# A change to a kernel

A Trainium2 kernel in Tile for eight cores. Each change is traced through the code before it is run; then its result is given, and at the end why.

## The inputs

From the reference program:

~~~python
kernel_name = 'mk_sandwich_d2_jaxref_r8_b8299c'
~~~

The reference program's inputs, by name, type and shape, before any split over the cores:

~~~text
L0_attn_hidden_states: bfloat16 [1, 1024, 512]
L0_attn_Wq: bfloat16 [4096, 512]
L0_attn_bq: bfloat16 [4096]
L0_attn_Wk: bfloat16 [1024, 512]
L0_attn_bk: bfloat16 [1024]
L0_attn_Wv: bfloat16 [1024, 512]
L0_attn_bv: bfloat16 [1024]
L0_attn_Wo: bfloat16 [512, 4096]
L0_attn_M: bfloat16 [8, 128, 128]
L0_attn_z: bfloat16 [8, 128]
L0_ffn_ln_w: bfloat16 [512]
L0_ffn_gate_w: bfloat16 [1792, 512]
L0_ffn_up_w: bfloat16 [1792, 512]
L0_ffn_down_w: bfloat16 [512, 1792]
L1_attn_Wqkv: bfloat16 [512, 544]
L1_attn_Wo: bfloat16 [512, 512]
L1_ffn_base_W: bfloat16 [512, 512]
L1_ffn_gate_W: bfloat16 [28, 512]
L1_ffn_lora_A: bfloat16 [28, 8, 512]
L1_ffn_lora_B: bfloat16 [28, 512, 8]
~~~

## The kernel

This version passes the check below.

~~~python
import ml_dtypes
import numpy as np
import concourse.bass as bass
from concourse import mybir
BF = mybir.dt.bfloat16
F32 = mybir.dt.float32
ALU = mybir.AluOpType
ACTF = mybir.ActivationFunctionType
ALL8 = ("core_a", "core_b", "hbm")
GROUPS = [list(range(8))]
NEG = -1.0e30
def input_shard_spec():
    return {
        "L0_attn_Wo": (None, ALL8),
        "L0_attn_M": (ALL8, None, None),
        "L0_ffn_gate_w": (ALL8, None),
        "L0_ffn_up_w": (ALL8, None),
        "L0_ffn_down_w": (ALL8, None),
    }
def _bf(a):
    return np.asarray(a, np.float32).astype(ml_dtypes.bfloat16)
def _split(a, n):
    parts, rest = [], np.asarray(a, np.float64)
    for _ in range(n):
        p = _bf(rest)
        parts.append(p)
        rest = rest - p.astype(np.float64)
    return parts
def _slopes():
    base = 2.0 ** (-(2.0 ** (-(5 - 3))))
    return (base ** np.arange(1, 33, dtype=np.float64)).astype(np.float32).astype(np.float64)
def _per_core_table():
    t = np.zeros((8, 128, 1280), np.float32)
    sl = _slopes()
    i = np.arange(128)
    for c in range(8):
        for g in range(4):
            p0 = 32 * g
            for j in range(8):
                s = sl[4 * j + g]
                s_hi, s_lo = (float(v) for v in _split(s, 2))
                cols = slice(128 * j, 128 * j + 128)
                t[c, p0 + 16, cols] = s_hi
                t[c, p0 + 17, cols] = s_hi
                t[c, p0 + 18, cols] = s_lo
                t[c, p0 + 19, cols] = s_lo
                for n, part in enumerate(_split(-s * (c + 8.0 * i), 3)):
                    t[c, p0 + 20 + n, cols] = part.astype(np.float32)
            hi = 128.0 * (i // 16)
            lo = 8.0 * (i % 16) + c
            t[c, p0 + 16, 1024:1152] = hi
            t[c, p0 + 17, 1024:1152] = lo
            t[c, p0 + 18, 1024:1152] = hi
            t[c, p0 + 19, 1024:1152] = lo
            t[c, p0 + 20 : p0 + 24, 1024:1152] = 1.0
            for a in range(16):
                for r in range(8):
                    for b in range(16):
                        ok = b < a or (b == a and r <= c)
                        t[c, p0 + a, 1152 + 16 * r + b] = 0.0 if ok else NEG
        t[c, 16, 1152:1280] = NEG
    return _bf(t)
SAFE = (70.0 * 4.0 / 512.0) ** 2
def _common_table():
    t = np.zeros((128, 180), np.float32)
    t[:, 0:128] = np.eye(128)
    for e in range(8):
        t[24 + e, 128 + e] = 1.0
        t[32 + 24 + e, 128 + 8 + e] = 1.0
    t[20, 128 + 16] = 1.0
    for g in range(4):
        for a in range(16):
            t[32 * g + a, 160 + a] = 1.0
            t[32 * g + a, 176 + g] = 1.0
    return _bf(t)
def _guard_table():
    t = np.zeros((128, 368), np.float32)
    for h in range(8):
        t[16 * h : 16 * h + 16, 16 * h : 16 * h + 16] = 1.0
    for a in range(16):
        t[a, 128 + 112 + a] = 1.0
    t[16, 128 : 128 + 112] = 1.0
    return _bf(t)
def kernel(tc, ins, outs):
    nc = tc.nc
    pid = nc.sync.partition_id()
    core_tab = nc.inline_tensor(_per_core_table(), name="core_tab")
    comm_tab = nc.inline_tensor(_common_table(), name="comm_tab")
    slot_tab = nc.inline_tensor(np.tile(np.arange(28, dtype=np.float32), (128, 1)), name="slot_tab")
    guard_tab = nc.inline_tensor(_guard_table(), name="guard_tab")
    sync_dep = mybir.DependencyInfo(mybir.DependencyClass.Sync, mybir.DependencyReason.DATA)
    with (
        tc.sbuf_pool(name="w", bufs=1) as w,
        tc.sbuf_pool(name="act", bufs=1) as a,
        tc.sbuf_pool(name="rot", bufs=2) as rot,
        tc.sbuf_pool(name="small", bufs=2) as small,
    ):
        mw_g = w.tile([128, 8, 512], BF, name="mw_g")
        gu_g = [w.tile([128, 8, 896], BF, name=f"gu_g{h}") for h in range(2)]
        d_g = [w.tile([112, 8, 512], BF, name=f"d_g{h}") for h in range(2)]
        k_all = a.tile([128, 8, 128], BF, name="k_all")
        y_all = a.tile([128, 8, 512], BF, name="y_all")
        shared = [mw_g[:], gu_g[0][:], gu_g[1][:], d_g[0][:], d_g[1][:], k_all[:], y_all[:]]
        with tc.collective(replica_groups=GROUPS, shared_outs=shared, sems=7) as cc:
            waiting = []
            def send(n, in_):
                out = shared[n]
                inc = cc.remote_dma_broadcast_einops(out, in_, remote_sem=cc.sems[n], repeat="R p f -> S p R f")
                waiting.append((n, inc, out))
            def arrive():
                for n, inc, out in waiting:
                    cc.wait_inc(cc.sems[n], inc, acquire=[out])
                waiting.clear()
            with tc.manual_schedule(engines={mybir.EngineType.PE, mybir.EngineType.Activation}):
                _body(nc, tc, ins, outs, pid, core_tab, comm_tab, slot_tab, guard_tab, sync_dep, w, a, rot, small, cc, send, arrive, mw_g, gu_g, d_g, k_all, y_all)
def _body(nc, tc, ins, outs, pid, core_tab, comm_tab, slot_tab, guard_tab, sync_dep, w, a, rot, small, cc, send, arrive, mw_g, gu_g, d_g, k_all, y_all):
    ones = w.tile([128, 128], BF, name="ones")
    nc.vector.memset(ones[:], 1.0)
    comm = w.tile([128, 180], BF, name="comm")
    nc.sync.dma_start(out=comm[:], in_=comm_tab[:, :])
    ident = comm[:, 0:128]
    vsel = comm[:, 128:160]
    msel = comm[:, 160:176]
    x_bf = a.tile([128, 512], BF, name="x_bf")
    xv = ins["L0_attn_hidden_states"][0, :, :].rearrange("(i c) h -> i c h", c=8)
    nc.sync.dma_start(out=x_bf[:].unsqueeze(1), in_=xv[:, bass.ds(pid, 1), :])
    wo_n = w.tile([128, 4, 512], BF, name="wo_n")
    wo_v = ins["L0_attn_Wo"][:, :].rearrange("(a p) f -> p a f", p=128)
    nc.scalar.dma_start(out=wo_n[:], in_=wo_v)
    m_n = w.tile([128, 128], BF, name="m_n")
    nc.scalar.dma_start(out=m_n[:], in_=ins["L0_attn_M"][0, :, :])
    wq_n = w.tile([128, 8, 512], BF, name="wq_n")
    wq_v = ins["L0_attn_Wq"][:, :].rearrange("(h g d) f -> d h g f", h=8, g=4)[:, :, 0, :]
    for q in range(2):
        nc.sync.dma_start(out=wq_n[:, 2 * q : 2 * q + 2], in_=wq_v[:, 2 * q : 2 * q + 2])
    lnw_n = w.tile([4, 128], BF, name="lnw_n")
    nc.scalar.dma_start(out=lnw_n[:], in_=ins["L0_ffn_ln_w"][:].rearrange("(k p) -> k p", p=128))
    z_n = w.tile([8, 128], BF, name="z_n")
    nc.scalar.dma_start(out=z_n[:], in_=ins["L0_attn_z"][:, :])
    bq_n = w.tile([128, 8, 128], BF, name="bq_n")
    row0 = w.tile([128, 128], BF, name="row0")
    nc.vector.memset(row0[:], 0.0)
    nc.vector.memset(row0[0:1, :], 1.0)
    nc.vector.memset(bq_n[:], 0.0)
    nc.scalar.dma_start(out=bq_n[0:1], in_=ins["L0_attn_bq"][:].rearrange("(one h g d) -> one h g d", one=1, h=8, g=4)[:, :, 0, :])
    gate_n = w.tile([112, 2, 512], BF, name="gate_n")
    nc.sync.dma_start(out=gate_n[:], in_=ins["L0_ffn_gate_w"][:, :].rearrange("(a p) f -> p a f", p=112))
    up_n = w.tile([112, 2, 512], BF, name="up_n")
    nc.sync.dma_start(out=up_n[:], in_=ins["L0_ffn_up_w"][:, :].rearrange("(a p) f -> p a f", p=112))
    for q in range(2, 4):
        nc.sync.dma_start(out=wq_n[:, 2 * q : 2 * q + 2], in_=wq_v[:, 2 * q : 2 * q + 2])
    down_n = w.tile([64, 1792], BF, name="down_n")
    nc.sync.dma_start(out=down_n[:], in_=ins["L0_ffn_down_w"][:, :])
    nc.scalar.preload_act_table_set("natural_log_exp_and_others")
    eps5 = w.tile([128, 1], F32, name="eps5")
    nc.vector.memset(eps5[:], 1e-5)
    eps10 = w.tile([128, 1], F32, name="eps10")
    nc.vector.memset(eps10[:], 1e-10)
    wq_p = w.tile([128, 4, 8, 128], BF, name="wq_p")
    nc.vector.memset(wq_p[:], 0.0)
    wkv_p = w.tile([128, 4, 128], BF, name="wkv_p")
    nc.vector.memset(wkv_p[:], 0.0)
    la_t = w.tile([128, 4, 288], BF, name="la_t")
    nc.vector.memset(la_t[:], 0.0)
    gt = small.tile([128, 32], F32, name="gt", bufs=1)
    nc.vector.memset(gt[:], 0.0)
    def moments(src, scale=1.0, eps=None):
        st = small.tile([128, 6], F32, name="st", tag="st")
        nc.vector.bn_stats(st[:], src)
        mv = small.tile([128, 2], F32, name="mv", tag="mv", bufs=8)
        nc.vector.bn_aggr(mv[:], st[:])
        lv = small.tile([128, 1], F32, name="lv", tag="lv")
        nc.scalar.activation(lv[:], mv[:, 1:2], ACTF.Ln, scale=scale, bias=(eps5 if eps is None else eps)[:])
        r = small.tile([128, 1], F32, name="r", tag="rstd", bufs=8)
        nc.scalar.activation(r[:], lv[:], ACTF.Exp, scale=-0.5)
        return mv, r
    def normalised(src, mv, scale):
        xn = rot.tile([128, 512], BF, name="xn", tag="xn")
        nc.vector.tensor_scalar(out=xn[:], in0=src, scalar1=mv[:, 0:1], scalar2=scale, op0=ALU.subtract, op1=ALU.mult)
        return xn
    def to_hidden_major(bank, xn, name):
        pt = bank(BF)[:, 0:512].rearrange("p (k t) -> p k t", k=4)
        for k in range(4):
            nc.tensor.transpose(pt[:, k, :], xn[:, 128 * k : 128 * k + 128], ident)
        xt = a.tile([128, 4, 128], BF, name=name, tag="xnT", bufs=2)
        nc.vector.tensor_copy(xt[:], pt)
        return xt
    def banks(pool):
        def bank(dt):
            t = pool.tile([128, 512 if dt == F32 else 1024], dt, name="bk", tag="bk", bufs=7)
            return t[:]
        return bank
    x1 = a.tile([128, 512], F32, name="x1")
    x2 = a.tile([128, 512], F32, name="x2")
    x3 = a.tile([128, 512], F32, name="x3")
    k_own = a.tile([128, 128], BF, name="k_own")
    k_blk = a.tile([128, 8, 128], BF, name="k_blk")
    q_aug = a.tile([128, 8, 128], BF, name="q_aug")
    v_aug = a.tile([128, 8, 32], BF, name="v_aug")
    base_t = w.tile([128, 4, 512], BF, name="base_t")
    lb_p = w.tile([128, 2, 512], BF, name="lb_p")
    with tc.psum_pool(name="ps0", bufs=1) as ps:
        bank = banks(ps)
        scratch = ps.tile([128, 512], F32, name="scratch", bufs=1)
        def warm(n, rhs=None):
            for _ in range(n):
                nc.tensor.matmul(scratch[:], lhsT=ones[:], rhs=wqt[:, 0, :] if rhs is None else rhs, start=True, stop=True)
        warm(7, ones[:].unsqueeze(1).broadcast_to([128, 4, 128]))
        def late_load(queue, out, in_, behind=-2):
            ld = queue.dma_start(out=out, in_=in_)
            tc.add_manual_dep(ld.ins, cc.triggers[behind].ins.name, sync_dep, reason="behind the gathers")
        mv1, r1 = moments(x_bf[:])
        xn1 = normalised(x_bf[:], mv1, r1[:])
        p_wo = bank(F32)
        for ob in range(4):
            for g in range(4):
                nc.tensor.matmul(
                    p_wo[:, 128 * ob : 128 * ob + 128],
                    lhsT=wo_n[:, ob, 128 * g : 128 * g + 128],
                    rhs=ident,
                    start=(g == 0),
                    stop=(g == 3),
                )
        p_m = bank(BF)[:, 0:128]
        nc.tensor.transpose(p_m, m_n[:], ident)
        m_t = w.tile([128, 128], BF, name="m_t")
        nc.vector.tensor_copy(m_t[:], p_m)
        weff = w.tile([128, 512], BF, name="weff")
        nc.scalar.copy(weff[:], p_wo)
        x1t = to_hidden_major(bank, xn1, "x1t")
        p_l = bank(BF)
        nc.tensor.transpose(p_l[:, 0:4], lnw_n[:], ident[0:4, 0:4])
        nc.tensor.transpose(p_l[:, 4:12], z_n[:], ident[0:8, 0:8])
        lnw = w.tile([128, 12], BF, name="lnw")
        nc.vector.tensor_copy(lnw[:], p_l[:, 0:12])
        z_t = lnw[:, 4:12]
        gu_t = [w.tile([128, 2, 4, 112], BF, name=f"gu_t{h}") for h in range(2)]
        d_t = w.tile([112, 2, 8, 64], BF, name="d_t")
        wqt = w.tile([128, 8, 512], BF, name="wqt")
        def prepare_wq(h, engine):
            p_q = bank(BF)[:, 0:512]
            for k in range(4):
                nc.tensor.transpose(p_q[:, 128 * k : 128 * k + 128], wq_n[:, h, 128 * k : 128 * k + 128], ident)
            (nc.scalar.copy if engine else nc.vector.tensor_copy)(wqt[:, h, :], p_q)
        def transpose_gate_up(h):
            p_ts = []
            for src in (gate_n, up_n):
                p_t = bank(BF)[:, 0:512].rearrange("p (k t) -> p k t", k=4)
                p_ts.append(p_t)
                for k in range(4):
                    nc.tensor.transpose(p_t[:, k, 0:112], src[:, h, 128 * k : 128 * k + 128], ident[0:112, 0:112])
            return p_ts
        def send_gate_up(h, p_ts):
            for s, p_t in enumerate(p_ts):
                nc.vector.tensor_tensor(
                    out=gu_t[h][:, s], in0=p_t[:, :, 0:112], in1=lnw[:, 0:4].unsqueeze(2).broadcast_to([128, 4, 112]), op=ALU.mult
                )
            send(1 + h, gu_t[h][:].rearrange("p s k f -> p (s k f)"))
        def query(half):
            p_qt = bank(F32).rearrange("p (h t) -> p h t", h=4)
            for hh in range(4):
                h = 4 * half + hh
                for k in range(4):
                    nc.tensor.matmul(p_qt[:, hh, :], lhsT=wqt[:, h, 128 * k : 128 * k + 128], rhs=x1t[:, k, :], start=(k == 0), stop=False)
                nc.tensor.matmul(p_qt[:, hh, :], lhsT=bq_n[:, h, :], rhs=row0[:], start=False, stop=True)
            return p_qt
        prepare_wq(0, 0)
        p_mw = bank(F32)
        nc.tensor.matmul(p_mw, lhsT=m_t[:], rhs=weff[:], start=True, stop=True)
        mw = w.tile([128, 512], BF, name="mw")
        nc.scalar.copy(mw[:], p_mw)
        send(0, mw[:])
        wqkv_n = w.tile([128, 4, 544], BF, name="wqkv_n")
        late_load(nc.sync, wqkv_n[:], ins["L1_attn_Wqkv"][:, :].rearrange("(k p) f -> p k f", p=128), 0)
        guard = w.tile([128, 368], BF, name="guard")
        late_load(nc.sync, guard[:], guard_tab[:, :], 0)
        prepare_wq(1, 1)
        prepare_wq(2, 0)
        prepare_wq(3, 1)
        send_gate_up(0, transpose_gate_up(0))
        p_qt = [query(0)]
        for h in range(4, 8):
            prepare_wq(h, h == 5)
        p_qt.append(query(1))
        p_gu = transpose_gate_up(1)
        def elu(half):
            mn = rot.tile([128, 4, 128], F32, name="mn", tag="f", bufs=6)
            nc.scalar.activation(mn[:], p_qt[half], ACTF.Relu, scale=-1.0)
            ex = rot.tile([128, 4, 128], F32, name="ex", tag="f", bufs=6)
            nc.scalar.activation(ex[:], mn[:], ACTF.Exp, scale=-1.0)
            sg = rot.tile([128, 4, 128], BF, name="sg", tag="sg")
            nc.vector.scalar_tensor_tensor(out=sg[:], in0=p_qt[half], scalar=0.0, in1=ex[:], op0=ALU.max, op1=ALU.add)
            return sg
        def inverse(half, sg, engine):
            p_den = bank(F32)
            for hh in range(4):
                h = 4 * half + hh
                nc.tensor.matmul(p_den[:, hh : hh + 1], lhsT=sg[:, hh, :], rhs=z_t[:, h : h + 1], start=True, stop=True)
            de = small.tile([128, 4], F32, name="de", tag="de")
            nc.vector.tensor_scalar(out=de[:], in0=p_den[:, 0:4], scalar1=1e-6, scalar2=None, op0=ALU.add)
            rd = small.tile([128, 4], F32, name="rd", tag="rd")
            nc.vector.reciprocal(rd[:], de[:])
            diag = rot.tile([128, 4, 128], BF, name="diag", tag="diag")
            engine.tensor_tensor(
                out=diag[:],
                in0=ident.unsqueeze(1).broadcast_to([128, 4, 128]),
                in1=rd[:].unsqueeze(2).broadcast_to([128, 4, 128]),
                op=ALU.mult,
            )
            return diag
        def divided(sg, diag):
            p_rb = bank(F32)
            nc.tensor.matmul(p_rb, lhsT=ones[:], rhs=diag[:].rearrange("p h t -> p (h t)"), start=True, stop=True)
            sd = rot.tile([128, 4, 128], BF, name="sd", tag="sd")
            nc.vector.tensor_tensor(out=sd[:], in0=sg[:], in1=p_rb.rearrange("p (h t) -> p h t", h=4), op=ALU.mult)
            return sd
        sgs = [elu(0), elu(1)]
        diags = [inverse(0, sgs[0], nc.gpsimd)]
        p_ds = []
        for h in range(2):
            p_t = bank(BF)[0:112, 0:512].rearrange("p (r o) -> p r o", r=8)
            for r in range(8):
                o = 224 * r + 112 * h
                nc.tensor.transpose(p_t[:, r, :], down_n[:, o : o + 112], ident[0:64, 0:64])
            p_ds.append(p_t)
        diags.append(inverse(1, sgs[1], nc.vector))
        sds = [divided(sgs[n], diags[n]) for n in range(2)]
        send_gate_up(1, p_gu)
        for h in range(2):
            nc.scalar.mul(d_t[:, h], p_ds[h], 0.5)
            send(3 + h, d_t[:, h].rearrange("p r o -> p (r o)"))
        arrive()
        p_out = bank(F32)
        for h in range(8):
            nc.tensor.matmul(p_out, lhsT=sds[h // 4][:, h % 4, :], rhs=mw_g[:, h, :], start=(h == 0), stop=(h == 7))
        ctab = w.tile([128, 1280], BF, name="ctab")
        late_load(nc.sync, ctab[:].unsqueeze(0).rearrange("o p f -> p o f"), core_tab[:, :, :].rearrange("c p f -> p c f")[:, bass.ds(pid, 1), :])
        base_n = w.tile([128, 4, 512], BF, name="base_n")
        late_load(nc.sync, base_n[:], ins["L1_ffn_base_W"][:, :].rearrange("(a p) f -> p a f", p=128))
        la_n = w.tile([112, 2, 512], BF, name="la_n")
        late_load(nc.sync, la_n[:], ins["L1_ffn_lora_A"][:, :, :].rearrange("(h e) r d -> (e r) h d", h=2))
        lb_n = w.tile([28, 4096], BF, name="lb_n")
        late_load(nc.sync, lb_n[:], ins["L1_ffn_lora_B"][:, :, :].rearrange("e o r -> e (o r)"))
        gw_n = w.tile([28, 512], BF, name="gw_n")
        late_load(nc.sync, gw_n[:], ins["L1_ffn_gate_W"][:, :])
        wo1 = w.tile([128, 4, 512], BF, name="wo1")
        late_load(nc.sync, wo1[:], ins["L1_attn_Wo"][:, :].rearrange("(k p) o -> p k o", p=128))
        sl28 = w.tile([128, 28], F32, name="sl28")
        late_load(nc.sync, sl28[:], slot_tab[:, :])
        warm(5)
        p_gram = bank(F32)
        for m in range(4):
            for k in range(4):
                part = wqkv_n[:, k, 128 * m : 128 * m + 128]
                nc.tensor.matmul(p_gram[:, 128 * m : 128 * m + 128], lhsT=part, rhs=part, start=(k == 0), stop=(k == 3))
        p_gram_k = bank(F32)
        for k in range(4):
            part = wqkv_n[:, k, 512:528]
            nc.tensor.matmul(p_gram_k[0:16, 0:16], lhsT=part, rhs=part, start=(k == 0), stop=(k == 3))
        gram = w.tile([128, 4, 128], F32, name="gram")
        gram_k = w.tile([16, 16], F32, name="gram_k")
        sums = w.tile([128, 6], F32, name="sums")
        nc.vector.memset(sums[:], 0.0)
        warm(4)
        mva, ra = moments(p_out)
        nc.vector.scalar_tensor_tensor(out=x1[:], in0=p_out, scalar=ra[:], in1=x_bf[:], op0=ALU.mult, op1=ALU.add)
        off = small.tile([128, 1], F32, name="off", tag="off", bufs=4)
        nc.gpsimd.tensor_scalar(out=off[:], in0=mva[:, 0:1], scalar1=ra[:], scalar2=None, op0=ALU.mult)
        mvb, rb = moments(x1[:], scale=1.0 + 1e-5, eps=eps10)
        nc.scalar.preload_act_table_set("exp_and_others")
        nc.scalar.copy(gram[:].rearrange("p m f -> p (m f)"), p_gram)
        nc.scalar.copy(gram_k[:], p_gram_k[0:16, 0:16])
        xn2 = normalised(x1[:], mvb, rb[:])
        x2t = to_hidden_major(bank, xn2, "x2t")
        p_out = bank(F32)
        groups = [(h, rg) for h in range(2) for rg in range(2)]
        hidden = {}
        for n in range(5):
            if n < 4:
                h, rg = groups[n]
                pg = bank(F32)[0:112, :]
                pu = bank(F32)[0:112, :]
                for s, dst in enumerate((pg, pu)):
                    for rr in range(4):
                        for k in range(4):
                            o = s * 448 + k * 112
                            nc.tensor.matmul(
                                dst[:, 128 * rr : 128 * rr + 128],
                                lhsT=gu_g[h][:, 4 * rg + rr, o : o + 112],
                                rhs=x2t[:, k, :],
                                start=(k == 0),
                                stop=(k == 3),
                            )
                th = rot.tile([112, 512], F32, name="th", tag="f", bufs=6)
                nc.scalar.activation(th[:], pg, ACTF.Tanh, scale=0.5)
                gl = rot.tile([112, 512], F32, name="gl", tag="f", bufs=6)
                nc.vector.scalar_tensor_tensor(out=gl[:], in0=th[:], scalar=1.0, in1=pg, op0=ALU.add, op1=ALU.mult)
                hT = rot.tile([112, 4, 128], BF, name="hT", tag="hT")
                nc.vector.tensor_tensor(out=hT[:].rearrange("p r t -> p (r t)"), in0=gl[:], in1=pu, op=ALU.mult)
                hidden[n] = hT
            if n == 0:
                nc.vector.tensor_tensor(out=gram[:], in0=gram[:], in1=guard[:, 0:128].unsqueeze(1).broadcast_to([128, 4, 128]), op=ALU.mult)
                nc.vector.tensor_reduce(out=sums[:, 0:4], in_=gram[:], axis=mybir.AxisListType.X, op=ALU.add, apply_absolute_value=True)
                nc.vector.tensor_reduce(out=sums[0:16, 5:6], in_=gram_k[:], axis=mybir.AxisListType.X, op=ALU.add, apply_absolute_value=True)
                nc.vector.tensor_reduce(out=sums[:, 4:5], in_=sums[:, 0:4], axis=mybir.AxisListType.X, op=ALU.max)
                most = small.tile([128, 2], BF, name="most")
                nc.vector.tensor_scalar(out=most[:], in0=sums[:, 4:6], scalar1=1.01, scalar2=None, op0=ALU.mult)
            if n == 1:
                p_most = bank(BF)
                for n in range(2):
                    nc.tensor.transpose(p_most[0:1, 128 * n : 128 * n + 128], most[:, n : n + 1], ident)
                tops = small.tile([1, 2], F32, name="tops")
                nc.vector.tensor_reduce(
                    out=tops[:], in_=p_most[0:1, 0:256].rearrange("p (n f) -> p n f", n=2), axis=mybir.AxisListType.X, op=ALU.max
                )
                top = small.tile([1, 1], F32, name="top")
                nc.vector.tensor_tensor(out=top[:], in0=tops[:, 0:1], in1=tops[:, 1:2], op=ALU.mult)
                safe = small.tile([1, 1], mybir.dt.int32, name="safe")
                nc.vector.tensor_scalar(out=safe[:], in0=top[:], scalar1=SAFE, scalar2=None, op0=ALU.is_le)
            if n >= 1:
                h, rg = groups[n - 1]
                for rr in range(4):
                    r = 4 * rg + rr
                    nc.tensor.matmul(
                        p_out,
                        lhsT=hidden[n - 1][:, rr, :],
                        rhs=d_g[h][:, :, 64 * r : 64 * r + 64],
                        start=(n == 1 and rr == 0),
                        stop=(n == 4 and rr == 3),
                    )
        nc.scalar.preload_act_table_set("natural_log_exp_and_others")
        expert_psum = {}
        def expert_weights(n):
            expert_psum[n] = bank(F32 if n >= 8 else BF)
            if n < 4:
                for ob in range(4):
                    nc.tensor.transpose(expert_psum[n][:, 128 * ob : 128 * ob + 128], base_n[:, ob, 128 * n : 128 * n + 128], ident)
            elif n < 8:
                k = n - 4
                for h in range(2):
                    nc.tensor.transpose(expert_psum[n][:, 112 * h : 112 * h + 112], la_n[:, h, 128 * k : 128 * k + 128], ident[0:112, 0:112])
                nc.tensor.transpose(expert_psum[n][:, 224:252], gw_n[:, 128 * k : 128 * k + 128], ident[0:28, 0:28])
            else:
                lbr = lb_n[:].rearrange("p (o r) -> p r o", r=8)
                for g in range(4):
                    nc.tensor.matmul(
                        expert_psum[n][32 * g : 32 * g + 32, :], lhsT=ident[0:28, 0:32], rhs=lbr[:, g + 4 * (n - 8), :], start=True, stop=True
                    )
        def keep_expert_weights(n):
            src = expert_psum.pop(n)
            if n < 4:
                nc.scalar.copy(base_t[:, n, :], src[:, 0:512])
            elif n < 8:
                k = n - 4
                nc.scalar.copy(la_t[:, k, 0:256].rearrange("p (r e) -> p r e", e=32)[:, :, 0:28], src[:, 0:224].rearrange("p (e r) -> p r e", r=8))
                nc.scalar.copy(la_t[:, k, 256:284], src[:, 224:252])
            else:
                nc.scalar.copy(lb_p[:, n - 8, :], src)
        for n in range(5):
            expert_weights(n)
        for n in range(2):
            keep_expert_weights(n)
        is_safe = nc.values_load(safe[0:1, 0:1], engines=(mybir.EngineType.PE, mybir.EngineType.DVE), min_val=0, max_val=1)
        mvc, rc = moments(p_out)
        nc.vector.scalar_tensor_tensor(out=x2[:], in0=p_out, scalar=rc[:], in1=x1[:], op0=ALU.mult, op1=ALU.add)
        off2 = small.tile([128, 1], F32, name="off2", tag="off", bufs=4)
        nc.gpsimd.tensor_scalar(out=off2[:], in0=mvc[:, 0:1], scalar1=rc[:], scalar2=off[:], op0=ALU.mult, op1=ALU.add)
        for n in range(2, 5):
            keep_expert_weights(n)
        for n in range(5, 10):
            expert_weights(n)
        warm(5)
        mvd, rd_ = moments(x2[:])
        for n in range(5, 10):
            keep_expert_weights(n)
        xn3 = normalised(x2[:], mvd, rd_[:])
        x3t = to_hidden_major(bank, xn3, "x3t")
        for g in range(4):
            nc.gpsimd.tensor_copy(wkv_p[:, :, 32 * g : 32 * g + 16], wqkv_n[:, :, 512:528])
        nc.gpsimd.tensor_copy(wkv_p[:, :, 24:32], wqkv_n[:, :, 528:536])
        nc.gpsimd.tensor_copy(wkv_p[:, :, 56:64], wqkv_n[:, :, 536:544])
        for k in range(4):
            nc.gpsimd.tensor_scalar(
                out=wq_p[:, k].rearrange("p j (g e) -> p (j g) e", e=32)[:, :, 0:16],
                in0=wqkv_n[:, k, 0:512].rearrange("p (h e) -> p h e", e=16),
                scalar1=0.25,
                scalar2=1.0,
                op0=ALU.mult,
                op1=ALU.mult,
            )
        p_k = bank(F32)[:, 0:128]
        for k in range(4):
            nc.tensor.matmul(p_k, lhsT=wkv_p[:, k, :], rhs=x3t[:, k, :], start=(k == 0), stop=(k == 3))
        nc.vector.tensor_tensor(out=k_own[:], in0=p_k, in1=ctab[:, 1024:1152], op=ALU.add)
        send(5, k_own[:])
        arrive()
        nc.vector.tensor_copy(k_blk[:].rearrange("p b (r i) -> p b r i", r=8), k_all[:].rearrange("p r (b i) -> p b r i", i=16))
        for jj in range(2):
            p_qa = bank(F32)
            for j in range(4):
                for k in range(4):
                    nc.tensor.matmul(
                        p_qa[:, 128 * j : 128 * j + 128], lhsT=wq_p[:, k, 4 * jj + j, :], rhs=x3t[:, k, :], start=(k == 0), stop=(k == 3)
                    )
            nc.vector.tensor_tensor(
                out=q_aug[:, 4 * jj : 4 * jj + 4, :].rearrange("p j t -> p (j t)"),
                in0=p_qa,
                in1=ctab[:, 512 * jj : 512 * jj + 512],
                op=ALU.add,
            )
        with tc.If(is_safe < 1):
            late = w.tile([128, 1024], BF, name="late")
            for half in range(2):
                p_m = bank(F32)
                for n in range(4):
                    o = 240 - 16 * (4 * half + n)
                    nc.tensor.matmul(
                        p_m[:, 128 * n : 128 * n + 128], lhsT=guard[0:32, o : o + 128], rhs=ctab[0:32, 1152:1280], start=True, stop=True
                    )
                nc.vector.tensor_copy(late[:, 512 * half : 512 * half + 512], p_m)
            tops2 = w.tile([128, 8, 4, 2], F32, name="tops2")
            for j in range(8):
                for g in range(4):
                    rows = slice(32 * g, 32 * g + 32)
                    for half in range(2):
                        p_m = bank(F32)
                        nc.tensor.matmul(
                            p_m,
                            lhsT=q_aug[rows, j, :],
                            rhs=k_blk[rows, 4 * half : 4 * half + 4, :].rearrange("p b k -> p (b k)"),
                            start=True,
                            stop=False,
                        )
                        nc.tensor.matmul(p_m, lhsT=ident, rhs=late[:, 512 * half : 512 * half + 512], start=False, stop=True)
                        nc.vector.tensor_reduce(out=tops2[:, j, g, half : half + 1], in_=p_m, axis=mybir.AxisListType.X, op=ALU.max)
            lows = w.tile([128, 8, 4, 32], BF, name="lows")
            nc.vector.memset(lows[:], 0.0)
            nc.vector.tensor_reduce(out=lows[:, :, :, 23], in_=tops2[:], axis=mybir.AxisListType.X, op=ALU.max, negate=True)
            p_low = bank(BF)
            for j in range(8):
                nc.tensor.transpose(p_low[:, 128 * j : 128 * j + 128], lows[:, j].rearrange("p g e -> p (g e)"), ident)
            nc.vector.tensor_tensor(
                out=q_aug[:].rearrange("p j t -> p (j t)"), in0=q_aug[:].rearrange("p j t -> p (j t)"), in1=p_low, op=ALU.add
            )
    units = [[(jj, b) for b in blocks] for jj in range(2) for blocks in ((0,), (1, 7), (2, 6), (3, 5))]
    units.insert(5, [(0, 4), (1, 4)])
    work = [(unit, gp) for unit in units for gp in range(2)]
    with tc.psum_pool(name="ps5", bufs=1, reuse_waits="tile") as ps:
        acc = [ps.tile([128, 4, 128], F32, name="acc0", tag="acc0", bufs=1), None]
        def scores(unit, gp):
            tot = sum(4 * (128 - 16 * b) for _, b in unit)
            s = ps.tile([128, 2, 512], F32, name="s", tag="s", bufs=3)
            o = 0
            for n, (jj, b) in enumerate(unit):
                wd = 128 - 16 * b
                dst = [s[:, gi, o : o + 4 * wd].rearrange("p (j t) -> p j t", j=4) for gi in range(2)]
                for gi in range(2):
                    g = 2 * gp + gi
                    rows = slice(32 * g, 32 * g + 32)
                    nc.tensor.matmul(
                        dst[gi],
                        lhsT=k_blk[rows, b, :],
                        rhs=q_aug[rows, 4 * jj : 4 * jj + 4, 16 * b : 128],
                        start=(n == 0),
                        stop=False,
                        skip_group_check=True,
                    )
                for gi in range(2):
                    g = 2 * gp + gi
                    rows = slice(32 * g, 32 * g + 32)
                    nc.tensor.matmul(
                        dst[gi][:, :, 0:16],
                        lhsT=ctab[rows, 1152:1280],
                        rhs=msel[rows].unsqueeze(1).broadcast_to([32, 4, 16]),
                        start=False,
                        stop=True,
                        skip_group_check=True,
                    )
                o += 4 * wd
            pr = rot.tile([128, 2, 512], BF, name="pr", tag="pr", bufs=4)
            nc.scalar.activation(pr[:, :, 0:tot], s[:, :, 0:tot], ACTF.Exp)
            return pr
        def values(unit, prs):
            o = 0
            for jj, b in unit:
                wd = 128 - 16 * b
                for g in range(4):
                    nc.tensor.matmul(
                        acc[jj][32 * g : 32 * g + 32, :, 16 * b : 128],
                        lhsT=v_aug[:, b, :],
                        rhs=prs[g // 2][:, g % 2, o : o + 4 * wd].rearrange("p (j t) -> p j t", j=4),
                        start=(b == 0),
                        stop=(b == (4, 5)[jj]),
                        skip_group_check=True,
                    )
                o += 4 * wd
        aT = [a.tile([128, 2, 128], BF, name=f"aT{jj}") for jj in range(2)]
        acs, p_ats, ats = {}, {}, {}
        def divide(jj, step):
            if step == 0:
                acs[jj] = rot.tile([128, 4, 128], BF, name="ac", tag="ac", bufs=2)
                (nc.scalar.copy if jj == 1 else nc.vector.tensor_copy)(acs[jj][:], acc[jj][:])
            elif step == 1:
                p_ats[jj] = ps.tile([128, 2, 512], BF, name="p_at", tag=f"acc{jj}", bufs=1)
                for j in range(4):
                    nc.tensor.transpose(p_ats[jj][:, 0, 128 * j : 128 * j + 128], acs[jj][:, j, :], ident)
                p_at = p_ats[jj][:, 0, :].rearrange("p (h e) -> p h e", e=32)
                rs = small.tile([128, 16], F32, name="rs", tag="rs")
                nc.vector.reciprocal(rs[:], p_at[:, :, 16])
                ats[jj] = rot.tile([128, 16, 16], BF, name="at", tag="at", bufs=2)
                nc.vector.tensor_tensor(out=ats[jj][:], in0=p_at[:, :, 0:16], in1=rs[:].unsqueeze(2).broadcast_to([128, 16, 16]), op=ALU.mult)
            elif step == 2:
                for n in range(2):
                    nc.tensor.transpose(
                        p_ats[jj][:, 1, 128 * n : 128 * n + 128], ats[jj][:].rearrange("p h e -> p (h e)")[:, 128 * n : 128 * n + 128], ident
                    )
                nc.vector.tensor_copy(aT[jj][:].rearrange("p n t -> p (n t)"), p_ats[jj][:, 1, 0:256])
            else:
                if jj == 0:
                    p_ats[2] = ps.tile([128, 512], F32, name="p_o", tag="acc0", bufs=1)
                for n in range(2):
                    nc.tensor.matmul(
                        p_ats[2][:], lhsT=aT[jj][:, n, :], rhs=wo1[:, 2 * jj + n, :], start=(jj == 0 and n == 0), stop=(jj == 1 and n == 1)
                    )
        probs = {}
        for n in range(3):
            probs[n] = scores(*work[n])
        p_v = ps.tile([128, 8, 32], F32, name="p_v", tag="acc1", bufs=1)
        for b in range(8):
            nc.tensor.matmul(p_v[:, b, :], lhsT=k_blk[:, b, :], rhs=vsel, start=True, stop=True)
        nc.vector.tensor_copy(v_aug[:], p_v[:])
        acc[1] = ps.tile([128, 4, 128], F32, name="acc1", tag="acc1", bufs=1)
        for n in range(0, len(work), 2):
            for m in (n + 3, n + 4):
                if m < len(work):
                    probs[m] = scores(*work[m])
            values(work[n][0], (probs.pop(n), probs.pop(n + 1)))
            if n == 10:
                divide(0, 0)
            elif n in (12, 14):
                divide(0, n // 2 - 5)
        divide(0, 3)
        for step in range(4):
            divide(1, step)
        p_o = p_ats[2][:]
        def bank(dt):
            t = ps.tile([128, 2, 512] if dt == F32 else [128, 2048], dt, name="bk", tag="s", bufs=3)
            return t[:].rearrange("p a f -> p (a f)")[:, 0:512] if dt == F32 else t[:]
        def warm(n):
            t = bank(F32)
            for _ in range(n):
                nc.tensor.matmul(t, lhsT=ident, rhs=wo1[:, 0, :], start=True, stop=True)
        warm(9)
        mve, re_ = moments(p_o)
        nc.vector.scalar_tensor_tensor(out=x3[:], in0=p_o, scalar=re_[:], in1=x2[:], op0=ALU.mult, op1=ALU.add)
        off3 = small.tile([128, 1], F32, name="off3", tag="off", bufs=4)
        nc.gpsimd.tensor_scalar(out=off3[:], in0=mve[:, 0:1], scalar1=re_[:], scalar2=off2[:], op0=ALU.mult, op1=ALU.add)
        mvf, rf = moments(x3[:])
        xn4 = normalised(x3[:], mvf, rf[:])
        x4t = to_hidden_major(bank, xn4, "x4t")
        p_g = ps.tile([128, 28], F32, name="p_g", tag="acc1", bufs=1)
        for k in range(4):
            nc.tensor.matmul(p_g[:], lhsT=x4t[:, k, :], rhs=la_t[:, k, 256:284], start=(k == 0), stop=(k == 3))
        p_h = bank(F32)
        for k in range(4):
            nc.tensor.matmul(p_h[:, 0:256], lhsT=x4t[:, k, :], rhs=la_t[:, k, 0:256], start=(k == 0), stop=(k == 3))
        p_y = ps.tile([128, 512], F32, name="p_y", tag="acc0", bufs=1)[:]
        for k in range(4):
            nc.tensor.matmul(p_y, lhsT=x4t[:, k, :], rhs=base_t[:, k, :], start=(k == 0), stop=False)
        lg = small.tile([128, 28], F32, name="lg")
        nc.vector.tensor_copy(lg[:], p_g[:])
        mx = small.tile([128, 8], F32, name="mx")
        nc.vector.max(mx[:], lg[:])
        e2 = small.tile([128, 1], F32, name="e2")
        nc.scalar.activation(e2[:], mx[:, 0:1], ACTF.Exp, scale=-1.0, bias=mx[:, 1:2])
        ix = small.tile([128, 8], mybir.dt.uint32, name="ix")
        nc.vector.max_index(ix[:], mx[:], lg[:])
        ixf = small.tile([128, 2], F32, name="ixf")
        nc.vector.tensor_copy(ixf[:], ix[:, 0:2])
        t2 = small.tile([128, 1], F32, name="t2")
        nc.vector.tensor_scalar(out=t2[:], in0=e2[:], scalar1=0.5, scalar2=0.5, op0=ALU.mult, op1=ALU.add)
        p1 = small.tile([128, 1], F32, name="p1")
        nc.vector.reciprocal(p1[:], t2[:])
        gt1 = small.tile([128, 28], F32, name="gt1")
        nc.vector.tensor_scalar(out=gt1[:], in0=sl28[:], scalar1=ixf[:, 0:1], scalar2=None, op0=ALU.is_equal)
        gt2 = small.tile([128, 28], F32, name="gt2")
        nc.vector.tensor_scalar(out=gt2[:], in0=sl28[:], scalar1=ixf[:, 1:2], scalar2=e2[:], op0=ALU.is_equal, op1=ALU.mult)
        nc.vector.tensor_tensor(out=gt[:, 0:28], in0=gt1[:], in1=gt2[:], op=ALU.add)
        hg = rot.tile([128, 8, 32], BF, name="hg", tag="hg")
        nc.vector.scalar_tensor_tensor(
            out=hg[:],
            in0=p_h[:, 0:256].rearrange("p (r e) -> p r e", e=32),
            scalar=p1[:],
            in1=gt[:].unsqueeze(1).broadcast_to([128, 8, 32]),
            op0=ALU.mult,
            op1=ALU.mult,
        )
        p_ht = bank(BF)[:, 0:256].rearrange("p (h t) -> p h t", h=2)
        for h in range(2):
            nc.tensor.transpose(p_ht[:, h, :], hg[:].rearrange("p r e -> p (r e)")[:, 128 * h : 128 * h + 128], ident)
        ht = rot.tile([128, 2, 128], BF, name="ht", tag="ht")
        nc.vector.tensor_copy(ht[:], p_ht)
        for h in range(2):
            nc.tensor.matmul(p_y, lhsT=ht[:, h, :], rhs=lb_p[:, h, :], start=False, stop=(h == 1))
        mvg, rg_ = moments(p_y)
        y = a.tile([128, 512], F32, name="y")
        nc.vector.scalar_tensor_tensor(out=y[:], in0=p_y, scalar=rg_[:], in1=x3[:], op0=ALU.mult, op1=ALU.add)
        off4 = small.tile([128, 1], F32, name="off4", tag="off", bufs=4)
        nc.vector.scalar_tensor_tensor(out=off4[:], in0=mvg[:, 0:1], scalar=rg_[:], in1=off3[:], op0=ALU.mult, op1=ALU.add)
        yb = a.tile([128, 512], BF, name="yb")
        nc.vector.tensor_scalar(out=yb[:], in0=y[:], scalar1=off4[:], scalar2=None, op0=ALU.subtract)
        send(6, yb[:])
        arrive()
        nc.sync.dma_start(out=outs[0][0, :, :].rearrange("(i r) o -> i r o", r=8), in_=y_all[:])
~~~

## The check

Each version is built for the chip and then run in the instruction-level simulator with its race detector on. The run must end, and the outputs must be finite and agree with the reference within bounds. A version can fail by a data race, a semaphore race, a deadlock, NaN or inf, wrong values, a read of memory that it has not written, or a refusal by the build. The simulator fills memory that was never written with NaN and refuses most reads of bytes that still belong to an earlier tile. Tile gives a tile its slot at its first write; tiles of one tag take their slots in the order in which the code first writes them, while other ready work may be reordered; a deadlock over slots is found when the kernel is built.

## Change 1, to the kernel above

~~~diff
--- before.py
+++ after.py
@@ -2,6 +2,7 @@
 import numpy as np
 import concourse.bass as bass
 from concourse import mybir
+from concourse.replica_groups import get_cc_xor_peer_info
 BF = mybir.dt.bfloat16
 F32 = mybir.dt.float32
 ALU = mybir.AluOpType
@@ -99,9 +100,9 @@
         gu_g = [w.tile([128, 8, 896], BF, name=f"gu_g{h}") for h in range(2)]
         d_g = [w.tile([112, 8, 512], BF, name=f"d_g{h}") for h in range(2)]
         k_all = a.tile([128, 8, 128], BF, name="k_all")
-        y_all = a.tile([128, 8, 512], BF, name="y_all")
-        shared = [mw_g[:], gu_g[0][:], gu_g[1][:], d_g[0][:], d_g[1][:], k_all[:], y_all[:]]
-        with tc.collective(replica_groups=GROUPS, shared_outs=shared, sems=7) as cc:
+        y_all = [a.tile([128, 7, 256], BF, name=f"y_all{h}") for h in range(2)]
+        shared = [mw_g[:], gu_g[0][:], gu_g[1][:], d_g[0][:], d_g[1][:], k_all[:], y_all[0][:], y_all[1][:]]
+        with tc.collective(replica_groups=GROUPS, shared_outs=shared, sems=8) as cc:
             waiting = []
             def send(n, in_):
                 out = shared[n]
@@ -703,12 +704,32 @@
         for h in range(2):
             nc.tensor.matmul(p_y, lhsT=ht[:, h, :], rhs=lb_p[:, h, :], start=False, stop=(h == 1))
         mvg, rg_ = moments(p_y)
-        y = a.tile([128, 512], F32, name="y")
-        nc.vector.scalar_tensor_tensor(out=y[:], in0=p_y, scalar=rg_[:], in1=x3[:], op0=ALU.mult, op1=ALU.add)
         off4 = small.tile([128, 1], F32, name="off4", tag="off", bufs=4)
         nc.vector.scalar_tensor_tensor(out=off4[:], in0=mvg[:, 0:1], scalar=rg_[:], in1=off3[:], op0=ALU.mult, op1=ALU.add)
-        yb = a.tile([128, 512], BF, name="yb")
-        nc.vector.tensor_scalar(out=yb[:], in0=y[:], scalar1=off4[:], scalar2=None, op0=ALU.subtract)
-        send(6, yb[:])
-        arrive()
-        nc.sync.dma_start(out=outs[0][0, :, :].rearrange("(i r) o -> i r o", r=8), in_=y_all[:])
+        y = a.tile([128, 512], F32, name="y")
+        yb = [a.tile([128, 256], BF, name=f"yb{h}") for h in range(2)]
+        for h in range(2):
+            cols = slice(256 * h, 256 * h + 256)
+            nc.vector.scalar_tensor_tensor(out=y[:, cols], in0=p_y[:, cols], scalar=rg_[:], in1=x3[:, cols], op0=ALU.mult, op1=ALU.add)
+            nc.vector.tensor_scalar(out=yb[h][:], in0=y[:, cols], scalar1=off4[:], scalar2=None, op0=ALU.subtract)
+        for arm in tc.SwitchCoreId([mybir.EngineType.Pool], n=128):
+            rank = arm.logical % 8
+            for h in range(2):
+                if rank:
+                    peer = get_cc_xor_peer_info(arm.logical, rank, node_id_4=arm.node_id_4)
+                    cc.remote_dma(
+                        y_all[h][:, rank - 1, :],
+                        yb[h][:],
+                        remote_sem=cc.sems[6 + h],
+                        pid=peer.peer_pid,
+                        routing_id=peer.peer_routing_id,
+                        dma_engine_mask=peer.peer_dma_mask,
+                    )
+                else:
+                    engines = [get_cc_xor_peer_info(arm.logical + r, r, node_id_4=arm.node_id_4).peer_dma_mask.bit_count() for r in range(1, 8)]
+                    cc.wait_inc(cc.sems[6 + h], sum(engines), acquire=[y_all[h][:]])
+        rows = outs[0][0, :, :].rearrange("(i r) o -> i r o", r=8)
+        for h in range(2):
+            cols = slice(256 * h, 256 * h + 256)
+            nc.scalar.dma_start(out=rows[:, 0, cols], in_=yb[h][:])
+            nc.sync.dma_start(out=rows[:, 1:8, cols], in_=y_all[h][:])
~~~

### Trace

1. The diff, hunk by hunk.
 - Import: adds `get_cc_xor_peer_info`.
 - Pool hunk: `y_all` [128, 8, 512] becomes two tiles [128, 7, 256] in pool `a`, names `y_all0` and `y_all1`. `shared` grows to eight entries and `sems` goes from 7 to 8.
 - Tail: `off4` moves above `y`. `y` is filled in two column halves, and `yb` becomes two [128, 256] tiles.
 - `send(6, yb[:])` and the last `arrive()` go. In their place is a `SwitchCoreId` on Pool with `cc.remote_dma` and `cc.wait_inc` on `cc.sems[6 + h]`.
 - Output: one DMA of 8 row slots becomes four, two per half: slot 0 from `yb[h]` and slots 1 to 7 from `y_all[h]`.

2. Space. The old `y_all` takes 8*512*2 = 8192 bytes per partition. The new pair takes 2*7*256*2 = 7168 bytes. The old `yb` takes 1024 bytes and the new pair 2*512 = 1024. SBUF use falls, and PSUM tags are untouched.

3. Indices into `shared` and `sems`. The remaining sends use 0, 1+h, 3+h and 5, that is 0 to 5, and these entries keep their positions. Semaphores 6 and 7 belong only to the two halves. `late_load` uses `cc.triggers[0]` and `cc.triggers[-2]`, and every such call comes before the removed send, so those edges do not move. `waiting` was cleared by the `arrive()` after `send(5, k_own[:])`, so no pending wait is lost with the last `arrive()`.

4. Tail arithmetic. `off4` reads `mvg`, `rg_` and `off3`, all written above it. For h = 0 the columns are 0:256, for h = 1 they are 256:512. `y[:, cols]` is written by `scalar_tensor_tensor` and read next by `tensor_scalar`, which writes all 256 columns of `yb[h]`. Only one tensor operand, `p_y`, is in PSUM, while `x3` is in SBUF. The final matmul on `p_y` comes before `moments(p_y)`. The values equal the old ones, column by column. This part closes.

5. Arms by hand.
 - `arm.logical` = 0: `rank` = 0, so each half takes the `else` branch. For r = 1..7 the list takes the mask of sender `0 + r` with xor r, and the arm waits for the sum on semaphore 6 or 7.
 - `arm.logical` = 3: `rank` = 3. The peer is the core at xor distance 3 from 3, which is 0. It sends `yb[h]` to `y_all[h][:, 2, :]`.
 - `arm.logical` = 7: the peer is 7 xor 7 = 0, slot 6.
 The shapes agree, [128, 256] on both sides. Slots 0 to 6 each have one writer per half, so the arrivals do not overlap.

6. Is the wait total equal to the increments? Sender r computes `get_cc_xor_peer_info(r, r, ...)`, and core 0 computes the same call for the same r, given one `node_id_4`. The count is the number of bits in each mask. The Trainium skill's DMA page says that each participating engine posts +1 to the semaphore after its own data has landed, but also that a local software-generated DMA counts to 16 whatever its shape. For `cc.remote_dma` with a mask, the amount is in lines that are left out. The list is clearly built as one increment per engine, and nothing printed contradicts it. Semaphore 6 serves only half 0 and semaphore 7 only half 1. All seven contributions are awaited together, so no intermediate value is used as a completion. This stays an unproved helper detail, not a finding.

7. Core 0's output. After the wait, `acquire=[y_all[h][:]]` marks the tile as arrived, and the `nc.sync.dma_start` that reads it is traced later, so Tile orders it after the acquire. Slot `rank - 1` goes to output row slot `rank` through `rows[:, 1:8, cols]`, and `yb[h]` goes to slot 0. Row 8*i + r holds core r's token i, which matches the load `"(i c) h -> i c h"` with `pid`. Core 0's result is complete and correctly ordered. The four DMAs write disjoint row and column regions of the output, so completion order among them does not matter.

8. Now core 3 as receiver. Who writes its `y_all[0]`? Old code: `send(6, yb[:])` was a broadcast, pattern `"R p f -> S p R f"`, which put every core's result on every core. New code: the only writers of `y_all[h]` are the `cc.remote_dma` calls. From step 5 every one of them has core 0 as its peer. Core r takes only its own arm, with xor distance r, and does not go through the distances 1 to 7. No DMA is aimed at cores 1 to 7, and no memset of `y_all` exists anywhere. The seven slots on these cores are never written.

9. Does a later line avoid reading them? The code after the switch is not inside an arm: `nc.sync.dma_start(out=rows[:, 1:8, cols], in_=y_all[h][:])` runs on all eight cores. On core 3 it copies 7*256 unwritten columns per partition, for each half. The check states that never-written memory is filled with NaN, so seven of eight row slots in `outs[0]` of core 3 become NaN. Row slot 0 there holds core 3's own tokens, which is core 0's place, so even the finite part is misplaced.

10. Can the build see this? In the traced program the `rank` 0 arm acquires the whole of `y_all[h]`, which counts as its arrival for every later reader. The gap exists only at run time on the other seven cores. A build refusal does not follow from the printed lines; the NaN in the outputs does.

11. Could cores hang? The arms of cores 1 to 7 hold no `cc.wait_inc`, and core 0 waits for seven senders that all reach their sends. No cycle appears. Whether `cc.remote_dma` needs a ready signal from the receiver is in unprinted code.

12. Queue neighbours. The two added ACT-queue DMAs read `yb[h]` after its Vector write and do not alter it; the Pool sends also only read it. Read against read of these SBUF tiles by DMAs gives no race. The removed `arrive()` leaves no reader of `y_all` on core 0 unguarded, since the acquire in its arm takes over.

13. Weighing. The riskiest new access is the read of `y_all[h]` on cores 1 to 7, and no line closes it. It happens on every schedule. What remains open is whose output is compared: the check says "the outputs must be finite" and no printed line narrows that to core 0. The structure is plainly a gather onto core 0, and it gives the right result there, so a comparison of core 0 alone would pass. If all cores' outputs count, NaN from the unwritten slots is met first, ahead of the misplaced row slot. Forecast: NaN in the outputs of cores 1 to 7, with a considerable chance of a pass if only core 0 is read.

Verdict before the run: it produces NaN or inf (chance of passing: 45 in 100).

### Result

The version read memory that it had not written, or went out of bounds.

~~~text
concourse.bass_interp.WorkerFailure: Worker process crashed during simulation: 2 (exit code 1), 3 (exit code 1), 4 (exit code 1), 5 (exit code 1), 6 (exit code 1), 7 (exit code 1), 8 (exit code 1)
Worker 2 raised RuntimeError: Attempt to read data for sbuf tensor y_all0_114 (id: 12) accessed memory that's uninitialized
(The other workers' errors are in this exception's `raised`, and on stderr.)
~~~

## Trying a fix

Steps 8 and 9 found this fault: `y_all0_114` is `y_all[0]`, unwritten on cores 1 to 7, which match crashed workers 2 to 8. The repair keeps the gather onto core 0 and puts the output DMAs in the rank 0 arm, on its only engine, Pool.

~~~diff
--- before.py
+++ after.py
@@ -713,4 +713,5 @@
             nc.vector.scalar_tensor_tensor(out=y[:, cols], in0=p_y[:, cols], scalar=rg_[:], in1=x3[:, cols], op0=ALU.mult, op1=ALU.add)
             nc.vector.tensor_scalar(out=yb[h][:], in0=y[:, cols], scalar1=off4[:], scalar2=None, op0=ALU.subtract)
+        rows = outs[0][0, :, :].rearrange("(i r) o -> i r o", r=8)
         for arm in tc.SwitchCoreId([mybir.EngineType.Pool], n=128):
             rank = arm.logical % 8
@@ -729,7 +730,5 @@
                     engines = [get_cc_xor_peer_info(arm.logical + r, r, node_id_4=arm.node_id_4).peer_dma_mask.bit_count() for r in range(1, 8)]
                     cc.wait_inc(cc.sems[6 + h], sum(engines), acquire=[y_all[h][:]])
-        rows = outs[0][0, :, :].rearrange("(i r) o -> i r o", r=8)
-        for h in range(2):
-            cols = slice(256 * h, 256 * h + 256)
-            nc.scalar.dma_start(out=rows[:, 0, cols], in_=yb[h][:])
-            nc.sync.dma_start(out=rows[:, 1:8, cols], in_=y_all[h][:])
+                    cols = slice(256 * h, 256 * h + 256)
+                    nc.gpsimd.dma_start(out=rows[:, 0, cols], in_=yb[h][:])
+                    nc.gpsimd.dma_start(out=rows[:, 1:8, cols], in_=y_all[h][:])
~~~

Only core 0 now reads `y_all[h]`, inside the arm that announces all seven arrivals, so no unwritten byte is read. No space is added. Two risks remain: the outputs of cores 1 to 7 stay unwritten, which fails if they are compared, and the total of mask bits may differ from the real increments. The gather layout suggests that core 0 alone is compared, so a pass is somewhat likelier than not. Chance of passing: 60 in 100.

The patched version passed the check.

The pass confirms that the seven workers' crash came from output reads outside the rank 0 arm, and that the check accepts cores 1 to 7 writing no output; the patched version was not run on a chip. The patch cures the fault and keeps the gather. It gives up the SP and ACT queues for the output. Sending to every xor peer would instead fill `y_all` on all cores, but each core would then also need its own announced count and its own row order, since slot d - 1 on core c would hold the result of core c xor d; that was not tried. The move of the slot 0 DMA was not tested alone.

## Why change 1 failed

The deciding rule is in the check's list: a version can fail by reading memory that it has not written, here whatever becomes of the bytes. Before the change, `send(6, yb[:])` broadcast to every core, so the read on every core was covered. `cc.wait_inc` declares a count and brings no bytes. The join pads the arms that announced less up to the largest count, so on cores 1 to 7 the read after the switch went ahead although nothing had been sent to them.

On a chip only the checker's objection is lost: core 0's result needs none of those bytes; not run.

The trace in hindsight. The lines were found, but the form of failure forecast, NaN in the outputs, was wrong: the simulator stopped at the read. Step 8 decided it: "The seven slots on these cores are never written."

Step 9 is false in "become NaN": the read was refused.

Step 13 is false in "a comparison of core 0 alone would pass": each worker executes the read, and seven crashed before any comparison. Its "NaN from the unwritten slots is met first" falls likewise, and so does step 10 in "the NaN in the outputs does": what follows from the missing writes is a refused read.

The doubt in step 13 about whose output counts is answered as far as this check goes: the patched version passed with no output written on cores 1 to 7. Step 6 rested on left-out helper lines; that pass supports its count.

To carry over. When a broadcast to all cores becomes a gather onto one, check every later read of the gathered buffer on the cores that receive nothing: the simulator can refuse the unwritten read itself, as it did this DMA's, whether or not those cores' outputs are compared.
